# A change to a kernel

A Trainium2 kernel in Tile for eight cores. Each change is traced through the code before it is run; then its result is given, and at the end why.

## The inputs

From the reference program:

~~~python
kernel_name = 'mk_seq_preln_d1_jaxref_r4_aba6a8'
~~~

The reference program's inputs, by name, type and shape, before any split over the cores:

~~~text
L0_attn_x: bfloat16 [8, 1024, 256]
L0_attn_gamma: bfloat16 [256]
L0_attn_Wq: bfloat16 [256, 1024]
L0_attn_Wkv: bfloat16 [256, 2048]
L0_attn_W_bilinear: bfloat16 [16, 64, 64]
L0_attn_Wo: bfloat16 [1024, 256]
L0_ffn_ln1_g: bfloat16 [256]
L0_ffn_ln1_b: bfloat16 [256]
L0_ffn_w1: bfloat16 [1024, 256]
L0_ffn_b1: bfloat16 [1024]
L0_ffn_ln2_g: bfloat16 [1024]
L0_ffn_ln2_b: bfloat16 [1024]
L0_ffn_w2: bfloat16 [256, 1024]
L0_ffn_b2: bfloat16 [256]
~~~

## The kernel

This version passes the check below.

~~~python
import numpy as np
import concourse.bass as bass
import concourse.tile as tile
from concourse import mybir
FP32 = mybir.dt.float32
FP16 = mybir.dt.float16
BF16 = mybir.dt.bfloat16
ACT = mybir.ActivationFunctionType
ALU = mybir.AluOpType
AX = mybir.AxisListType
N = 1024
DIM = 256
NT = 8
NP = 8
EPS = 1e-5
def input_shard_spec():
    return {"L0_attn_x": (("core_a", "core_b", "hbm"), None, None)}
def _tables():
    d = 64
    theta = (1.0 / np.float32(10000.0) ** (np.arange(0, d, 2, dtype=np.float32) / np.float32(d))).astype(np.float32)
    fr = np.arange(N, dtype=np.float32)[:, None] * theta[None, :]
    emb = np.concatenate([fr, fr], axis=-1).astype(np.float32)
    c, s = np.cos(emb).T, np.sin(emb).T
    idx = np.arange(64)
    sgn = np.where(idx % 2 == 0, -1.0, 1.0)[:, None]
    cos2 = np.concatenate([c, c], 0)
    sin_signed = np.concatenate([s * sgn] * 2, 0)
    sin_partner = np.concatenate([s[idx ^ 1]] * 2, 0)
    perm = (np.arange(128)[None, :] * 8 + np.arange(8)[:, None]).reshape(-1)
    tab = np.stack([cos2, sin_signed, sin_partner], 1)[:, :, perm].astype(np.float16)
    col = np.where(np.arange(128) % 2 == 0, 1.0, -1.0).astype(np.float32)[:, None]
    return tab, col
def kernel(tc, ins, outs):
    nc = tc.nc
    I = {k[3:]: v[tuple(slice(None) for _ in v.shape)] for k, v in ins.items()}
    out = outs[0]
    tab_np, sgn_np = _tables()
    tab_d = nc.inline_tensor(tab_np, name="rope_tab")
    sgn_d = nc.inline_tensor(sgn_np, name="row_sign")
    eye_d = nc.inline_tensor(np.eye(128, dtype=np.float16), name="eye16")
    from contextlib import ExitStack
    with ExitStack() as st:
        cp = st.enter_context(tc.sbuf_pool(name="const", bufs=1))
        wp = st.enter_context(tc.sbuf_pool(name="work", bufs=2))
        dp = st.enter_context(tc.tile_pool(name="dram", bufs=1, space=bass.MemoryType.DRAM))
        psS = st.enter_context(tc.psum_pool(name="psS", bufs=3))
        psM = st.enter_context(tc.psum_pool(name="psM", bufs=2))
        held = [0]
        def mtile(shape, dt=FP32):
            return psM.tile(shape, dt, name="m", tag="m")
        x_sb = cp.tile([128, NT, DIM], BF16, name="x_sb")
        xv = I["attn_x"][0].rearrange("(p t) d -> p t d", p=128)
        nc.sync.dma_start(out=x_sb[:, 0:4], in_=xv[:, 0:4])
        nc.scalar.dma_start(out=x_sb[:, 4:8], in_=xv[:, 4:8])
        wq = cp.tile([128, 2, 1024], BF16, name="wq")
        wkv = cp.tile([128, 2, 2048], BF16, name="wkv")
        nc.sync.dma_start(out=wkv[:], in_=I["attn_Wkv"].rearrange("(c p) n -> p c n", p=128))
        nc.scalar.dma_start(out=wq[:], in_=I["attn_Wq"].rearrange("(c p) n -> p c n", p=128))
        ident = cp.tile([128, 128], FP16, name="ident")
        nc.gpsimd.dma_start(out=ident[:], in_=eye_d[:, :])
        vecs = cp.tile([128, 6, 2], BF16, name="vecs")
        nc.gpsimd.dma_start(out=vecs[:, 0, :], in_=I["attn_gamma"].rearrange("(c p) -> p c", p=128), allow_slow_non_contiguous=True)
        tab = cp.tile([128, 3, 1024], FP16, name="tab")
        nc.gpsimd.dma_start(out=tab[:], in_=tab_d[:, :, :])
        sgn = cp.tile([128, 1], FP32, name="sgn")
        nc.gpsimd.dma_start(out=sgn[:], in_=sgn_d[:, :])
        bd = cp.tile([128, NP, 128], BF16, name="bd")
        bdp = cp.tile([128, NP, 128], BF16, name="bdp")
        nc.gpsimd.memset(bd[:], 0.0)
        nc.gpsimd.memset(bdp[:], 0.0)
        W = I["attn_W_bilinear"]
        for par in range(2):
            o = 64 * par
            wv_ = W[par::2].rearrange("q d e -> d q e")
            nc.sync.dma_start(out=bd[o:o + 64, :, o:o + 64], in_=wv_)
            nc.sync.dma_start(out=bdp[o:o + 64:2, :, o:o + 64], in_=wv_[1::2])
            nc.sync.dma_start(out=bdp[o + 1:o + 64:2, :, o:o + 64], in_=wv_[0::2])
        wo = cp.tile([128, 8, DIM], BF16, name="wo")
        nc.sync.dma_start(out=wo[:], in_=I["attn_Wo"].rearrange("(c p) n -> p c n", p=128))
        nc.gpsimd.dma_start(out=vecs[:, 1, :], in_=I["ffn_ln1_g"].rearrange("(c p) -> p c", p=128), allow_slow_non_contiguous=True)
        nc.gpsimd.dma_start(out=vecs[:, 2, :], in_=I["ffn_ln1_b"].rearrange("(c p) -> p c", p=128), allow_slow_non_contiguous=True)
        hv = cp.tile([128, 3, 8], BF16, name="hv")
        nc.gpsimd.dma_start(out=hv[:, 0, :], in_=I["ffn_b1"].rearrange("(c p) -> p c", p=128), allow_slow_non_contiguous=True)
        nc.gpsimd.dma_start(out=hv[:, 1, :], in_=I["ffn_ln2_g"].rearrange("(c p) -> p c", p=128), allow_slow_non_contiguous=True)
        nc.gpsimd.dma_start(out=hv[:, 2, :], in_=I["ffn_ln2_b"].rearrange("(c p) -> p c", p=128), allow_slow_non_contiguous=True)
        b2bc = cp.tile([128, DIM], BF16, name="b2bc")
        nc.gpsimd.dma_start(out=b2bc[:], in_=I["ffn_b2"].partition_broadcast(128))
        ET = mybir.EngineType
        st.enter_context(tc.manual_schedule(engines={ET.PE, ET.DVE, ET.Activation, ET.Pool, ET.SP}))
        st6 = cp.tile([128, NT, 6], FP32, name="st6")
        mv = cp.tile([128, NT, 2], FP32, name="mv")
        rr = cp.tile([128, NT], FP32, name="rr")
        xnT = cp.tile([128, 2, N], FP16, name="xnT")
        xh = cp.tile([128, NT, DIM], FP16, name="xh")
        gam = cp.tile([128, 2], FP32, name="gam")
        mhalf = cp.tile([128, NT], FP32, name="mhalf")
        nc.gpsimd.memset(mhalf[:], -0.5)
        nc.gpsimd.tensor_copy(out=gam[:], in_=vecs[:, 0, :])
        def double_rstd(r, var, n):
            nc.gpsimd.tensor_scalar(out=r, in0=var, scalar1=1.0 + EPS, scalar2=EPS * EPS, op0=ALU.mult, op1=ALU.add)
            nc.gpsimd.tensor_tensor(out=r, in0=r, in1=mhalf[:, 0:n], op=ALU.pow)
        for h in range(2):
            for t in range(4 * h, 4 * h + 4):
                nc.vector.bn_stats(out=st6[:, t, :], in_=x_sb[:, t, :])
                nc.vector.bn_aggr(out=mv[:, t, :], in_=st6[:, t, :])
            double_rstd(rr[:, 4 * h:4 * h + 4], mv[:, 4 * h:4 * h + 4, 1], 4)
        for h in range(2):
            for t in range(4 * h, 4 * h + 4):
                nc.vector.tensor_scalar(out=xh[:, t, :], in0=x_sb[:, t, :], scalar1=mv[:, t, 0:1],
                                        scalar2=rr[:, t:t + 1], op0=ALU.subtract, op1=ALU.mult)
            for c in range(2):
                pt = mtile([128, 512], FP16)
                for i in range(4):
                    t = 4 * h + i
                    nc.tensor.transpose(out=pt[:, i * 128:(i + 1) * 128], in_=xh[:, t, c * 128:(c + 1) * 128], identity=ident[:])
                if c == 0:
                    nc.vector.tensor_scalar(out=xnT[:, c, h * 512:(h + 1) * 512], in0=pt[:], scalar1=gam[:, c:c + 1], scalar2=None, op0=ALU.mult)
                else:
                    nc.scalar.activation(out=xnT[:, c, h * 512:(h + 1) * 512], in_=pt[:], func=ACT.Copy, scale=gam[:, c:c + 1])
        kt = cp.tile([128, NP, N], FP16, name="kt")
        va = cp.tile([128, NT, 16, 65], FP16, name="va")
        qz = [cp.tile([128, 2, 512], FP16, name=f"qz{p}") for p in range(NP)]
        def pool_head():
            nc.gpsimd.tensor_scalar(out=bdp[:], in0=bdp[:], scalar1=sgn[:, 0:1], scalar2=None, op0=ALU.mult)
        def pool_head2():
            nc.gpsimd.memset(va[:, :, :, 64:65], 1.0)
            for p in range(NP):
                nc.gpsimd.memset(qz[p][64:128, 0, :], 0.0)
                nc.gpsimd.memset(qz[p][0:64, 1, :], 0.0)
        def g_k(p):
            kraw = wp.tile([128, N], FP16, name="kraw")
            for j in range(2):
                while held[0]:
                    yield
                ps = mtile([128, 512])
                for c in range(2):
                    nc.tensor.matmul(ps[:], wkv[:, c, p * 128:(p + 1) * 128], xnT[:, c, j * 512:(j + 1) * 512], start=c == 0, stop=c == 1)
                nc.scalar.copy(out=kraw[:, j * 512:(j + 1) * 512], in_=ps[:])
                yield
            kc = wp.tile([128, N], FP16, name="kc")
            ks = wp.tile([128, N], FP16, name="ks")
            for j in range(2):
                s = slice(j * 512, (j + 1) * 512)
                nc.gpsimd.tensor_tensor(out=kc[:, s], in0=kraw[:, s], in1=tab[:, 0, s], op=ALU.mult)
                e = nc.vector if p == 0 else nc.gpsimd
                e.tensor_tensor(out=ks[:, s], in0=kraw[:, s], in1=tab[:, 2, s], op=ALU.mult)
            yield
            yield
            yield
            for j in range(2):
                while held[0]:
                    yield
                ps = mtile([128, 512])
                nc.tensor.matmul(ps[:], bd[:, p, :], kc[:, j * 512:(j + 1) * 512], start=True, stop=False)
                nc.tensor.matmul(ps[:], bdp[:, p, :], ks[:, j * 512:(j + 1) * 512], start=False, stop=True)
                nc.scalar.mul(out=kt[:, p, j * 512:(j + 1) * 512], in_=ps[:], mul=0.125)
                yield
        def g_v(p):
            for tb in range(2):
                while held[0]:
                    yield
                ps = mtile([128, 4, 128])
                for i in range(4):
                    t = tb * 4 + i
                    for c in range(2):
                        nc.tensor.matmul(ps[:, i, :], xnT[:, c, t * 128:(t + 1) * 128],
                                         wkv[:, c, 1024 + p * 128:1024 + (p + 1) * 128], start=c == 0, stop=c == 1)
                nc.scalar.copy(out=va[:, tb * 4:(tb + 1) * 4, 2 * p:2 * p + 2, 0:64],
                               in_=ps[:].rearrange("p i (h d) -> p i h d", h=2))
                yield
        def g_q(p, half):
            o = half * 512
            while held[0]:
                yield
            ps = mtile([128, 512])
            for c in range(2):
                nc.tensor.matmul(ps[:], wq[:, c, p * 128:(p + 1) * 128], xnT[:, c, o:o + 512], start=c == 0, stop=c == 1)
            qraw = wp.tile([128, 512], FP16, name="qraw")
            nc.scalar.copy(out=qraw[:], in_=ps[:])
            yield
            qsw = wp.tile([128, 512], FP16, name="qsw")
            nc.sync.dma_start(out=qsw[0:128:2, :], in_=qraw[1:128:2, :])
            nc.sync.dma_start(out=qsw[1:128:2, :], in_=qraw[0:128:2, :])
            qa = wp.tile([128, 512], FP16, name="qa")
            nc.gpsimd.tensor_tensor(out=qa[:], in0=qraw[:], in1=tab[:, 0, o:o + 512], op=ALU.mult)
            yield
            yield
            qb = wp.tile([128, 512], FP16, name="qb")
            nc.gpsimd.tensor_tensor(out=qb[:], in0=qsw[:], in1=tab[:, 1, o:o + 512], op=ALU.mult)
            yield
            yield
            for par in range(2):
                s = slice(64 * par, 64 * par + 64)
                nc.vector.tensor_tensor(out=qz[p][s, par, :], in0=qa[s, :], in1=qb[s, :], op=ALU.add)
            yield
        w1q = cp.tile([128, 2, 1024], BF16, name="w1q")
        gp = cp.tile([128, 8, 256], FP16, name="gp")
        b1f = cp.tile([128, 8], FP32, name="b1f")
        g1s = cp.tile([128, 2, 2], FP32, name="g1s")
        dbc = cp.tile([128, DIM], FP32, name="dbc")
        sc = cp.tile([128, 8], FP32, name="sc")
        ones_bf = cp.tile([128, 1], BF16, name="ones_bf")
        ones16c = cp.tile([128, 1], FP16, name="ones16c")
        onesf = cp.tile([128, 128], FP32, name="onesf")
        ones16 = cp.tile([128, 128], FP16, name="ones16")
        ab = cp.tile([128, 2], FP32, name="ab")
        mn = cp.tile([128, 2], FP32, name="mn")
        g2f = cp.tile([128, 8, 1], FP32, name="g2f")
        wt = wp.tile([128, 2, 8, DIM], BF16, name="g", tag="g", bufs=1)
        wz = wp.tile([128, 2, 8, DIM], BF16, name="gq", tag="gq", bufs=1)
        w1t = wt[:, 0].rearrange("p a b -> p (a b)")
        w2t = wt[:, 1].rearrange("p a b -> p (a b)")
        neg = wz[:, 0].rearrange("p a b -> p (a b)")
        nc.sync.dma_start_transpose(out=w1t.rearrange("p (a b) -> p a b", a=2), in_=I["ffn_w1"])
        nc.sync.dma_start_transpose(out=wt[:, 1], in_=I["ffn_w2"])
        def g_prep():
            nc.gpsimd.memset(ones_bf[:], 1.0)
            nc.gpsimd.memset(ones16c[:], 1.0)
            nc.gpsimd.memset(onesf[:], 1.0)
            nc.gpsimd.memset(ones16[:], 1.0 / 1024)
            nc.gpsimd.tensor_copy(out=b1f[:], in_=hv[:, 0, :])
            nc.gpsimd.tensor_copy(out=g2f[:, :, 0], in_=hv[:, 1, :])
            bb = wp.tile([128, 8, 128], BF16, name="bb", tag="aT")
            nc.gpsimd.tensor_copy(out=bb[:], in_=hv[:, 2, :].unsqueeze(2).to_broadcast([128, 8, 128]))
            for k in range(2):
                nc.vector.tensor_reduce(out=ab[:, k:k + 1], in_=wt[:, k], axis=AX.XY, op=ALU.add, apply_absolute_value=True)
            yield
            while held[0]:
                yield
            pm = mtile([128, 2])
            held[0] = 1
            nc.tensor.matmul(pm[:], onesf[:], ab[:], start=True, stop=True)
            yield
            nc.vector.tensor_scalar(out=mn[:], in0=pm[:], scalar1=1.0 / (1024 * 256), scalar2=EPS, op0=ALU.mult, op1=ALU.max)
            held[0] = 0
            nc.vector.reciprocal(out=sc[:, 0:2], in_=mn[:])
            nc.vector.reciprocal(out=sc[:, 2:4], in_=sc[:, 0:2])
            yield
            nc.gpsimd.tensor_scalar(out=g1s[:, 0, :], in0=vecs[:, 1, :], scalar1=sc[:, 2:3], scalar2=None, op0=ALU.mult)
            nc.gpsimd.tensor_scalar(out=g1s[:, 1, :], in0=vecs[:, 2, :], scalar1=sc[:, 2:3], scalar2=None, op0=ALU.mult)
            for src, dst, k in ((w2t, wz[:, 1].rearrange("p a b -> p (a b)"), 1),
                                (w1t, w1q[:].rearrange("p a b -> p (a b)"), 0)):
                nc.vector.tensor_scalar(out=neg, in0=src, scalar1=sc[:, k:k + 1], scalar2=-0.5, op0=ALU.mult, op1=ALU.is_lt)
                yield
                nc.vector.tensor_scalar(out=dst, in0=src, scalar1=sc[:, k:k + 1], scalar2=0.5, op0=ALU.mult, op1=ALU.is_gt)
                yield
                nc.vector.tensor_tensor(out=dst, in0=dst, in1=neg, op=ALU.subtract)
                yield
            w2q = wz[:, 1]
            g2 = xh
            for c in range(8):
                nc.vector.tensor_scalar(out=g2[:, c, :], in0=w2q[:, c, :], scalar1=g2f[:, c, :], scalar2=None, op0=ALU.mult)
                if c % 4 == 3:
                    yield
            yield
            while held[0]:
                yield
            pc = mtile([128, DIM])
            held[0] = 1
            for c in range(8):
                nc.tensor.matmul(pc[:], ones16[:], g2[:, c, :], start=c == 0, stop=c == 7)
            yield
            csum = wp.tile([128, DIM], FP16, name="csum", tag="qraw")
            nc.vector.tensor_copy(out=csum[:], in_=pc[:])
            held[0] = 0
            yield
            for c in range(8):
                nc.vector.tensor_tensor(out=gp[:, c, 0:DIM], in0=g2[:, c, :], in1=csum[:], op=ALU.subtract)
                if c % 2 == 1:
                    yield
            while held[0]:
                yield
            pd = mtile([128, DIM])
            held[0] = 1
            for c in range(8):
                nc.tensor.matmul(pd[:], bb[:, c, :], w2q[:, c, :], start=c == 0, stop=c == 7)
            yield
            nc.vector.scalar_tensor_tensor(out=dbc[:], in0=pd[:], scalar=sc[:, 3:4], in1=b2bc[:], op0=ALU.mult, op1=ALU.add)
            held[0] = 0
            yield
        every_d = dp.tile([8, 128, NT, DIM], BF16, name="every")
        obuf = cp.tile([128, NT, DIM], BF16, name="obuf")
        x1d = {}
        def g_post(t, attn, hslot, hTt):
            aT = wp.tile([128, 8, 128], FP16, name="aT", tag="aT")
            nc.sync.dma_start_transpose(out=aT[:], in_=attn[:])
            yield
            yield
            yield
            yield
            while held[0]:
                yield
            py = mtile([128, DIM])
            held[0] = 1
            for c in range(8):
                nc.tensor.matmul(py[:], aT[:, c, :], wo[:, c, :], start=c == 0, stop=c == 7)
            yield
            x1 = wp.tile([128, DIM], FP32, name="x1")
            nc.vector.tensor_tensor(out=x1[:], in0=py[:], in1=x_sb[:, t, :], op=ALU.add)
            held[0] = 0
            s6 = wp.tile([128, 6], FP32, name="s6")
            m2 = wp.tile([128, 2], FP32, name="m2")
            r2 = wp.tile([128, 1], FP32, name="r2")
            nc.vector.bn_stats(out=s6[:], in_=x1[:])
            nc.vector.bn_aggr(out=m2[:], in_=s6[:])
            double_rstd(r2[:], m2[:, 1:2], 1)
            yield
            xd = wp.tile([128, DIM], FP32, name="xd", bufs=5)
            nc.gpsimd.tensor_tensor(out=xd[:], in0=x1[:], in1=dbc[:], op=ALU.add)
            x1d[t] = xd
            yield
            xh1 = wp.tile([128, DIM], FP16, name="xh1")
            nc.vector.tensor_scalar(out=xh1[:], in0=x1[:], scalar1=m2[:, 0:1], scalar2=r2[:], op0=ALU.subtract, op1=ALU.mult)
            yield
            while held[0]:
                yield
            pt = mtile([128, 2, 128], FP16)
            for c in range(2):
                nc.tensor.transpose(out=pt[:, c, :], in_=xh1[:, c * 128:(c + 1) * 128], identity=ident[:])
            for c in range(2):
                nc.scalar.activation(out=hTt[:, c, hslot * 128:(hslot + 1) * 128], in_=pt[:, c, :], func=ACT.Identity,
                                     scale=g1s[:, 0, c:c + 1], bias=g1s[:, 1, c:c + 1])
            yield
        def g_ffn(tiles, hTt):
            n = 128 * len(tiles)
            g = wp.tile([128, 8, 512], FP16, name="g", tag="g", bufs=1)
            gq = wp.tile([128, 8, 512], BF16, name="gq", tag="gq", bufs=1)
            for hc in range(8):
                while held[0]:
                    yield
                ph = mtile([128, 512])
                for c in range(2):
                    nc.tensor.matmul(ph[:, 0:n], w1q[:, c, hc * 128:(hc + 1) * 128], hTt[:, c, 0:n], start=c == 0, stop=c == 1)
                nc.scalar.activation(out=g[:, hc, 0:n], in_=ph[:, 0:n], func=ACT.Gelu, bias=b1f[:, hc:hc + 1])
                nc.gpsimd.tensor_tensor(out=gq[:, hc, 0:n], in0=g[:, hc, 0:n], in1=g[:, hc, 0:n], op=ALU.mult)
            yield
            yield
            q = {}
            for i, t in enumerate(tiles):
                s = slice(i * 128, (i + 1) * 128)
                while held[0]:
                    yield
                pq = mtile([128, 2])
                held[0] = 1
                for hc in range(8):
                    nc.tensor.matmul(pq[:, 0:1], g[:, hc, s], ones16c[:], start=hc == 0, stop=hc == 7)
                for hc in range(8):
                    nc.tensor.matmul(pq[:, 1:2], gq[:, hc, s], ones_bf[:], start=hc == 0, stop=hc == 7)
                yield
                q = wp.tile([128, 4], FP32, name="q4")
                nc.vector.tensor_scalar(out=q[:, 0:2], in0=pq[:], scalar1=1.0 / 1024, scalar2=None, op0=ALU.mult)
                held[0] = 0
                nc.gpsimd.tensor_tensor(out=q[:, 2:3], in0=q[:, 0:1], in1=q[:, 0:1], op=ALU.mult)
                nc.gpsimd.tensor_tensor(out=q[:, 1:2], in0=q[:, 1:2], in1=q[:, 2:3], op=ALU.subtract)
                nc.gpsimd.tensor_scalar(out=q[:, 1:2], in0=q[:, 1:2], scalar1=EPS, scalar2=None, op0=ALU.add)
                nc.gpsimd.tensor_tensor(out=q[:, 1:2], in0=q[:, 1:2], in1=mhalf[:, 0:1], op=ALU.pow)
                nc.gpsimd.tensor_tensor(out=q[:, 3:4], in0=q[:, 1:2], in1=sc[:, 3:4], op=ALU.mult)
                while held[0]:
                    yield
                po = mtile([128, 256])
                held[0] = 1
                for hc in range(8):
                    nc.tensor.matmul(po[:], g[:, hc, s], gp[:, hc, :], start=hc == 0, stop=hc == 7)
                yield
                nc.vector.scalar_tensor_tensor(out=obuf[:, t, :], in0=po[:], scalar=q[:, 3:4], in1=x1d[t][:], op0=ALU.mult, op1=ALU.add)
                held[0] = 0
                yield
        attn = {t: cp.tile([128, 1024], FP16, name=f"attn{t}") for t in range(6)}
        attn[6], attn[7] = attn[0], attn[1]
        hA = cp.tile([128, 2, 512], FP16, name="hA")
        hB = cp.tile([128, 2, 512], FP16, name="hB")
        units = [(p, t) for p in range(NP) for t in range(4)] + [(p, t) for t in range(4, 8) for p in range(NP)]
        LAG = 3
        starts = {}
        def at(slot, gen):
            starts.setdefault(slot, []).append(gen)
        gk = {p: g_k(p) for p in range(NP)}
        gq_ = {(p, h): g_q(p, h) for p in range(NP) for h in range(2)}
        gv = {p: g_v(p) for p in range(NP)}
        for p in range(NP):
            b = 8 * p
            at(max(b - 13, 0), gk[p])
            at(max(b - 10, 0), gq_[p, 0])
            at(b, gv[p])
            at(b + 12 if p < 7 else 57, gq_[p, 1])
        at(10, g_prep())
        for i in range(4):
            at(2 * (28 + i + LAG) + 3, g_post(i, attn[i], i, hA))
        at(86, g_ffn([0, 1, 2, 3], hA))
        for i in range(4, 8):
            at(2 * (8 * i + 7 + LAG) + 3, g_post(i, attn[i], i - 4, hB))
        at(146, g_ffn([4, 5, 6, 7], hB))
        Pt, Ss, Os = {}, {}, {}
        def finish(g):
            if g in active:
                active.remove(g)
            for _ in g:
                pass
        def qk(s):
            p, t = units[s // 2]
            if s % 2 == 0:
                finish(gk[p])
                finish(gq_[p, t // 4])
            par, tl = s % 2, t % 4
            S = psS.tile([128, N], FP32, name="S", tag="S")
            Ss[s] = S
            for j in range(2):
                nc.tensor.matmul(S[:, j * 512:(j + 1) * 512], qz[p][:, par, tl * 128:(tl + 1) * 128],
                                 kt[:, p, j * 512:(j + 1) * 512], start=True, stop=True)
        def soft(s):
            u, par = s // 2, s % 2
            if par == 0:
                Pt[u] = wp.tile([128, 2, N], FP16, name="P", tag="P", bufs=4)
            P, S = Pt[u], Ss.pop(s)
            nm = wp.tile([128, 1], FP32, name="nm", bufs=6)
            nc.vector.tensor_reduce(out=nm[:], in_=S[:], axis=AX.X, op=ALU.max, negate=True)
            nc.scalar.activation(out=P[:, par, :], in_=S[:], func=ACT.Exp, bias=nm[:, 0:1])
            if par == 1:
                PT = wp.tile([128, 16, 128], FP16, name="PT", tag="PT", bufs=4)
                nc.sync.dma_start_transpose(out=PT[:], in_=P[:].rearrange("p a n -> p (a n)"))
                Pt[u] = PT
        def pv(s):
            u, par = s // 2, s % 2
            p, t = units[u]
            if par == 0:
                Os[u] = mtile([128, 2, 65])
            PT, O = Pt[u], Os[u]
            for c in range(8):
                nc.tensor.matmul(O[:, par, :], PT[:, par * 8 + c, :], va[:, c, 2 * p + par, :], start=c == 0, stop=c == 7)
            if par == 1:
                Pt.pop(u)
        def norm(u):
            p, t = units[u]
            O = Os.pop(u)
            rc = wp.tile([128, 2, 1], FP32, name="rc", bufs=4)
            nc.vector.reciprocal(out=rc[:], in_=O[:, :, 64:65])
            nc.vector.tensor_tensor(out=attn[t][:, p * 128:(p + 1) * 128].rearrange("p (h d) -> p h d", h=2),
                                    in0=O[:, :, 0:64], in1=rc[:].to_broadcast([128, 2, 64]), op=ALU.mult)
        pool_head()
        active = []
        k0, q0 = gk[0], gq_[0, 0]
        next(k0)
        next(q0)
        next(k0)
        next(q0)
        next(k0)
        next(q0)
        pool_head2()
        for g in (k0, q0):
            finish(g)
        next(gk[1])
        next(gk[1])
        next(gk[1])
        next(gq_[1, 0])
        qk(0)
        qk(1)
        for s in range(190):
            if s + 2 < 128:
                qk(s + 2)
            if s < 128:
                soft(s)
            if s >= 2 * LAG + 2 and s % 2 == 0 and s // 2 - LAG - 1 < 64:
                norm(s // 2 - LAG - 1)
            active.extend(starts.pop(s, []))
            for g in list(active):
                try:
                    next(g)
                except StopIteration:
                    active.remove(g)
            if 0 <= s - 2 * LAG < 128:
                pv(s - 2 * LAG)
            if s > 140 and not active and not starts:
                break
        groups = [list(range(8))]
        with tc.collective(replica_groups=groups, shared_outs=[every_d[:]], sems=1) as cc:
            (recv,) = cc.sems
            inc = cc.remote_dma_broadcast_einops(every_d[:].rearrange("r p t d -> r p (t d)"), obuf[:].rearrange("p t d -> p (t d)"), remote_sem=recv, repeat="R p f -> S R p f")
            cc.wait_inc(recv, inc, acquire=[every_d[:]])
        ov = out.rearrange("b (p t) d -> b p t d", p=128)
        engs = [nc.sync, nc.scalar, nc.sync, nc.scalar, nc.sync, nc.scalar, nc.sync, nc.scalar]
        for r in range(8):
            engs[r].dma_start(out=ov[r], in_=every_d[r])
~~~

## The check

Each version is built for the chip and then run in the instruction-level simulator with its race detector on. The run must end, and the outputs must be finite and agree with the reference within bounds. A version can fail by a data race, a semaphore race, a deadlock, NaN or inf, wrong values, a read of memory that it has not written, or a refusal by the build. The simulator fills memory that was never written with NaN and refuses most reads of bytes that still belong to an earlier tile. Tile gives a tile its slot at its first write; tiles of one tag take their slots in the order in which the code first writes them, while other ready work may be reordered; a deadlock over slots is found when the kernel is built. The race detector takes semaphore waits and drains, with what follows from them, as order. Queue order serves between TensorE's matmuls and transposes, except in the row-tile case below; on another engine it does not order a compute instruction's write after an earlier compute instruction's read, whatever the distance. It also counts as data races, when nothing orders them, two engines on one PSUM bank and 32-partition quadrant, reads included; two matmuls from different row tiles of one tiling mode into one bank and quadrant; and two Pool instructions in which different Q7 cores both read or both write the same 16 partitions, the cores being counted from each operand's start partition. A wait on an engine's compute instruction covers its earlier compute instructions. Most reads of SBUF or PSUM bytes last written under another tensor's name are refused, padding included.

## Change 1, to the kernel above

~~~diff
--- before.py
+++ after.py
@@ -189,6 +189,8 @@
             nc.gpsimd.tensor_tensor(out=qb[:], in0=qsw[:], in1=tab[:, 1, o:o + 512], op=ALU.mult)
             yield
             yield
+            yield
+            yield
             for par in range(2):
                 s = slice(64 * par, 64 * par + 64)
                 nc.vector.tensor_tensor(out=qz[p][s, par, :], in0=qa[s, :], in1=qb[s, :], op=ALU.add)
@@ -370,7 +372,7 @@
         hA = cp.tile([128, 2, 512], FP16, name="hA")
         hB = cp.tile([128, 2, 512], FP16, name="hB")
         units = [(p, t) for p in range(NP) for t in range(4)] + [(p, t) for t in range(4, 8) for p in range(NP)]
-        LAG = 3
+        LAG = 5
         starts = {}
         def at(slot, gen):
             starts.setdefault(slot, []).append(gen)
@@ -380,7 +382,7 @@
         for p in range(NP):
             b = 8 * p
             at(max(b - 13, 0), gk[p])
-            at(max(b - 10, 0), gq_[p, 0])
+            at(max(b - 13, 0), gq_[p, 0])
             at(b, gv[p])
             at(b + 12 if p < 7 else 57, gq_[p, 1])
         at(10, g_prep())
@@ -410,13 +412,13 @@
         def soft(s):
             u, par = s // 2, s % 2
             if par == 0:
-                Pt[u] = wp.tile([128, 2, N], FP16, name="P", tag="P", bufs=4)
+                Pt[u] = wp.tile([128, 2, N], FP16, name="P", tag="P", bufs=3)
             P, S = Pt[u], Ss.pop(s)
             nm = wp.tile([128, 1], FP32, name="nm", bufs=6)
             nc.vector.tensor_reduce(out=nm[:], in_=S[:], axis=AX.X, op=ALU.max, negate=True)
             nc.scalar.activation(out=P[:, par, :], in_=S[:], func=ACT.Exp, bias=nm[:, 0:1])
             if par == 1:
-                PT = wp.tile([128, 16, 128], FP16, name="PT", tag="PT", bufs=4)
+                PT = wp.tile([128, 16, 128], FP16, name="PT", tag="PT", bufs=6)
                 nc.sync.dma_start_transpose(out=PT[:], in_=P[:].rearrange("p a n -> p (a n)"))
                 Pt[u] = PT
         def pv(s):
~~~

### Trace

1. The hunks in order.
   - `g_q` gains two `yield`s between the `qb` multiply and the adds into `qz`.
   - `LAG` goes from 3 to 5. This moves `pv`, `norm` and the `g_post` starts; the numbers 86 and 146 for `g_ffn` stay.
   - `gq_[p, 0]` starts at `max(b - 13, 0)` instead of `max(b - 10, 0)`; it uses tags `qraw`, `qsw`, `qa`, `qb`, `m`.
   - Tag `P` goes from 4 to 3 buffers and tag `PT` from 4 to 6.

2. Space. `P` and `PT` are 4096 B each per partition, so the net growth is 4096 B. The const tiles add up to about 120,288 B and the work tags to about 86,592 B (of which `P` 12,288 and `PT` 24,576), 206,880 B in all. The Trainium skill's SBUF page gives about 208 KiB usable, which is 212,992 B, so this fits.

3. `g_q` steps. Step 1 is the matmul and `qraw`, step 2 the swap DMAs and `qa`, step 4 `qb`, step 8 the adds. With start 8p-13 the adds come at 8p-6, and `finish(gq_[p, t // 4])` runs at slot 8p-2. For p=1 one step runs before the loop, steps 2 to 7 run in slots 0 to 5, and `finish` at slot 6 does step 8. No `while held[0]` lies after step 1, so `finish` cannot spin there.

4. Are two buffers of `qa` enough? `gq_[3,0]` is due at 11, but `g_prep` holds `m` then, so it runs 12 to 19. `gq_[0,1]` runs 12 to 19. `gq_[4,0]` starts at 19 and first writes `qa` at 20, after both adds. `gq_[1,1]` runs 20 to 27, `gq_[5,0]` writes `qa` at 28, and `gq_[2,1]`, held at 28, writes it at 30. Late: `gq_[5,1]` 52 to 59, `gq_[7,1]` writes at 58, `gq_[6,1]` at 61. At most two are live at once. `csum` borrows a `qraw` slot from 23 to 27, with `qraw` of `gq_[5,0]` first written later in slot 27 than its last use.

5. `P`: written in `soft(2u)` and `soft(2u+1)`, read by the transpose in `soft(2u+1)`. Three slots are reused only after that transpose is in the code. `PT` of unit u is written at slot 2u+1 and last read by `pv` at 2u+1+10. In slot 2u+11 `soft` writes `PT` of u+5 before that `pv`, so six are live, which matches `bufs=6`; u+6 comes at 2u+13.

6. `O` in tag `m`: allocated by `pv` at slot 2u+10, released by `norm(u)` at 2u+12. The parity against the odd `g_post` starts is as with 2u+6 and 2u+8, so `held` still leaves one of the two slots for `O`.

7. `g_post` step count: step 1 emits the `aT` transpose; steps 2 to 4 are bare yields; step 5 emits `py`; step 6 `x1`; step 7 `xd`; step 8 `xh1`; step 9 `pt` and the activations into `hTt`. So the `hTt` write comes eight slots after the start, or later if held.

8. First group: starts `2 * (28 + i + LAG) + 3` are 69, 71, 73, 75. `py` falls at 73, 75, 77, 79, each cleared one slot later; older generators step first, so no `pt` stalls. The last `hA` write is at 83, and `g_ffn` at 86 reads after it.

9. Second group: starts `2 * (8 * i + 7 + LAG) + 3` are 91, 107, 123, 139. Does tile 7 make 146? Starting at 139, `py` is at 143, `x1` at 144, `xd` at 145, `xh1` at 146 and the write of `hB[:, c, 384:512]` at 147. With `LAG = 3` the start was 135 and the write 143.

10. At slot 146 `active` holds that `g_post`, then the new `g_ffn`. `held[0]` has been 0 since slot 144. The first `next` of `g_ffn` therefore emits all eight `hc` rounds, with `nc.tensor.matmul(ph[:, 0:n], ..., hTt[:, c, 0:n], ...)` and n = 512. Columns 384:512 of `hB` have had no write: posts 4, 5 and 6 filled only 0:384, and `hB` is a const tile filled nowhere else. Dependencies follow the code's order and Tile makes the later activation wait for this read, so nothing supplies the data first.

11. Weighing. The fault is certain on every schedule. The matmuls read never-written SBUF, and NaN in `ph`, `g` and tile 7 of `obuf` would only follow from that. The buffer counts, space and slot order close without fault. The forecast is a read of memory that was never written.

Verdict before the run: it reads memory that it has not written, or goes out of bounds (chance of passing: 3 in 100).

### Result

The version read memory that it had not written, or went out of bounds.

~~~text
concourse.bass_interp.WorkerFailure: Worker process crashed during simulation: 1 (exit code 1), 2 (exit code 1), 3 (exit code 1), 4 (exit code 1), 5 (exit code 1), 6 (exit code 1), 7 (exit code 1), 8 (exit code 1)
Worker 1 raised RuntimeError: Attempt to read data for sbuf tensor hB_242 (id: 58) accessed memory that's partially uninitialized
(The other workers' errors are in this exception's `raised`, and on stderr.)
~~~

## Trying a fix

Steps 9 and 10 found this fault. The refused tensor `hB_242` is `hB`, partially uninitialized because only tile 7's columns 384:512 lack a write when `g_ffn([4, 5, 6, 7], hB)` steps at 146. The start must follow `LAG`, as the `g_post` starts do.

~~~diff
--- before.py
+++ after.py
@@ -392,5 +392,5 @@
         for i in range(4, 8):
             at(2 * (8 * i + 7 + LAG) + 3, g_post(i, attn[i], i - 4, hB))
-        at(146, g_ffn([4, 5, 6, 7], hB))
+        at(2 * (63 + LAG) + 14, g_ffn([4, 5, 6, 7], hB))
         Pt, Ss, Os = {}, {}, {}
         def finish(g):
~~~

With `LAG = 5` the start becomes 150, three slots after the `hB` write at 147, the distance the passing kernel had. The generator then ends near slot 164, inside `range(190)`, and the pending start keeps the loop from breaking. The start at 86 still follows the last `hA` write at 83. No buffer is added, so space is unchanged. A race hidden behind the early stop remains the main risk. Chance of passing: 92 in 100.

The patched version passed the check.

The run confirms that moving the start to `2 * (63 + LAG) + 14` ends the refused read and that no further fault shows in this check; the patched version was not run on a chip. It cures the fault and keeps every hunk of the change. "The start must follow `LAG`" is too strong: a fixed start of 147 or later also follows the write. The second `g_ffn` now starts four slots later in the code's order. `at(86, g_ffn([0, 1, 2, 3], hA))` stays fixed and would come too early from `LAG = 7`.

## Why change 1 failed

The case turns on emission order: Tile draws dependencies from the order in which the code emits instructions, and the generators' start slots and yields fix that order. A read emitted before a write therefore never waits for it.

Before the change nothing but the spacing of the start numbers protected these lines; `g_ffn` itself has no wait for its posts.

A chip would be harmed too (not run): the matmuls would take whatever SBUF held, and Tile would order the later activation behind them, so tile 7 would be wrong.

The trace in hindsight. The forecast was right, and steps 7, 9 and 10 decided it. The first result settles that the build accepted the space and the slot counts of steps 2 and 5, since the simulator ran. The patched version, which keeps all hunks, passed, so together they held no further fault for this check; no run tested one of them alone. No step rested on left-out lines, and the trace named no second fault.

To carry over. When a software-pipeline lag changes, recompute every start slot derived from it against the fixed slots of its consumers, counting the producer's yields up to its last write, for the last tile as well as the first group.
